# A change to a kernel

A Trainium2 kernel in Tile for eight cores. Each change is traced through the code before it is run; then its result is given, and at the end why.

## The inputs

From the reference program:

~~~python
kernel_name = 'mk_adaln_d1_jaxref_r8_351b4a'
~~~

The reference program's inputs, by name, type and shape, before any split over the cores:

~~~text
L0_attn_x: bfloat16 [4, 512, 128]
L0_attn_Wq: bfloat16 [128, 128]
L0_attn_bq: bfloat16 [128]
L0_attn_Wk: bfloat16 [128, 128]
L0_attn_bk: bfloat16 [128]
L0_attn_Wv: bfloat16 [128, 128]
L0_attn_bv: bfloat16 [128]
L0_attn_Wo: bfloat16 [128, 128]
L0_attn_bo: bfloat16 [128]
L0_attn_Wrf: bfloat16 [1, 16, 8, 64]
L0_ffn_Wqkv: bfloat16 [6, 128, 3072]
L0_ffn_q_scale: bfloat16 [6, 64]
L0_ffn_k_scale: bfloat16 [6, 64]
L0_ffn_Wo: bfloat16 [6, 1024, 128]
L0_ffn_ln_g: bfloat16 [6, 128]
L0_ffn_ln_b: bfloat16 [6, 128]
L0_ffn_W1: bfloat16 [6, 128, 682]
L0_ffn_b1: bfloat16 [6, 682]
L0_ffn_W2: bfloat16 [6, 341, 128]
L0_ffn_b2: bfloat16 [6, 128]
L0_c: bfloat16 [4, 128]
L0_wmod: bfloat16 [128, 768]
~~~

## The kernel

This version passes the check below. Parts that the changes do not touch are left out, as marked.

~~~python
import ml_dtypes
import numpy as np
import concourse.bass as bass
import concourse.tile as tile
from concourse import mybir
F32 = mybir.dt.float32
BF16 = mybir.dt.bfloat16
ALU = mybir.AluOpType
ACT = mybir.ActivationFunctionType
L = 6
H = 16
T = 256
HB = 34
W = T + HB
NK = T + 33
EPS_LN = 1e-5
INNER = 341
RG = [list(range(8))]
def input_shard_spec():
    return {}
def _tables():
    f = np.arange(32)
# ... lines 23 to 25 left out
    def tab(t, sign):
        t = np.asarray(t, np.float64)
        ang = t[None, :] * inv[:, None]
        s = sc[:, None] ** (sign * (t - 111.0)[None, :] / 16.0)
        r = np.stack([np.cos(ang) * s, -np.sin(ang) * s, np.sin(ang) * s], 1)
        return np.tile(r, (4, 1, 1))
    own = np.concatenate([tab(np.arange(256), 1), tab(np.arange(256), -1)], 1)
    halo = np.concatenate([tab(np.arange(-33, 2), -1), tab([0, 1], 1)], 2)
    return (2.0 ** 12 * np.concatenate([own.reshape(128, -1), halo.reshape(128, -1)], 1)).astype(np.float32)
def _masks():
    m = np.zeros((2, 32, 128), np.float32)
    i = np.arange(32)[:, None]
    a = np.arange(64)[None, :]
    m[:, :, 0:64] = np.where((a >= i) & (a <= i + 32), 0.0, -1e30)
    m[0, 0, 64:96] = -1e30
    return np.tile(m, (1, 4, 1))
def _fallback_tables():
    h = 2.0 * np.arange(32)
    inv = 1.0 / 10000.0 ** (h / 64.0)
    sc = (h + 0.4 * 64) / (1.4 * 64)
    def tab(t, sign):
        t = np.asarray(t, np.float64)[:, None]
        s = sc[None, :] ** (sign * (t - 48.0) / 16.0)
        return np.stack([np.cos(t * inv) * s, np.sin(t * inv) * s], 1)
    own = np.concatenate([tab(np.arange(128), 1), tab(np.arange(128), -1)], 1)
    i = np.arange(128)[:, None, None]
    j = np.arange(160)[None, None, :] - 32
    tile_ = np.arange(4)[None, :, None]
    m = np.where((j <= i) & (j >= i - 32) & (j + 128 * tile_ >= 0), 0.0, -1e30)
    return own.astype(np.float32), tab(np.arange(-32, 0), -1).astype(np.float32), m.astype(np.float32)
def _consts():
    c = {}
    c["ident"] = np.eye(128, dtype=np.float32)
    p = np.arange(128)[:, None]
    m = np.arange(128)[None, :]
    c["b32"] = (p // 32 == m // 32).astype(np.float32)
    c["den"] = np.ones((128, 128), np.float32)
    c["sel"] = (np.arange(128)[:, None] // 64 == np.arange(2)[None, :]).astype(np.float32)
    col = np.arange(128)[None, :]
    c["ti"] = (col % 32 == p % 32).astype(np.float32)
    c["te"] = ((col % 64 < 32) & (p % 32 == 0)).astype(np.float32)
    c["mean"] = np.full((128, 128), 1.0 / 128, np.float32)
    c["cen"] = (np.eye(128) - 1.0 / 128).astype(np.float32)
    bm = np.zeros((128, 16), np.float32)
    for p in range(128):
        bm[p, p // 8] = 1.0
    c["bmask"] = bm
    hm = np.zeros((128, 8, 128), np.float32)
    for cc in range(8):
        for p in range(128):
            hd = 2 * cc + p // 64
            hm[p, cc, hd * 8:hd * 8 + 8] = 1.0
    c["hmask"] = hm.reshape(128, 1024)
    bo = np.zeros((128, 128), np.float32)
    bo[:64, :64] = 1.0
    bo[64:, 64:] = 1.0
# ... lines 82 to 87 left out
    return np.concatenate([c[n] for n in names], 1), offs
def kernel(tc, ins, outs):
# ... lines 90 to 93 left out
    with es:
        cp = es.enter_context(tc.tile_pool(name="cp", bufs=1))
        e2 = contextlib.ExitStack()
        wk = e2.enter_context(tc.tile_pool(name="wk", bufs=2))
        wk3 = e2.enter_context(tc.tile_pool(name="wk3", bufs=3))
        ps = e2.enter_context(tc.tile_pool(name="ps", bufs=1, space=bass.MemoryType.PSUM))
        def bankA():
            return ps.tile([128, 512], F32, name="bankA", bufs=2)
        def bankM():
            return ps.tile([128, 512], F32, name="bankM", bufs=2)
        bS = ps.tile([128, 2, 512], F32, name="bS")
        bO = ps.tile([128, 2, 512], F32, name="bO")
        V = nc.vector
        class _Act:
            def __init__(self):
                self.pre = None
                self.seen = []
            def _dep(self, inst, to):
                tc.add_manual_dep(inst.ins, to.ins.name, mybir.DependencyInfo(mybir.DependencyClass.NoSync, mybir.DependencyReason.DATA), reason="function set order")
            def load(self, name):
                p = nc.scalar.preload_act_table_set(name)
                for i in self.seen:
                    self._dep(p, i)
                self.pre, self.seen = p, []
            def _run(self, i, func=None):
                if func in (ACT.Square, ACT.Identity, ACT.Copy):
                    return i
                if self.pre is not None:
                    self._dep(i, self.pre)
                self.seen.append(i)
                return i
            def activation(self, **kw):
                return self._run(nc.scalar.activation(**kw), kw["func"])
            def copy(self, **kw):
                return self._run(nc.scalar.copy(**kw), ACT.Copy)
        S = _Act()
        G = nc.gpsimd
        MM = nc.tensor.matmul
# ... lines 132 to 134 left out
        x4 = cp.tile([128, 4, 128], BF16, name="x4")
        x_d = ins["L0_attn_x"].rearrange("b s d -> (b s) d")
        nc.sync.dma_start(out=x4[:, 0:2, :], in_=x_d[bass.ds(slot * 256 + (1 - half) * 256, 256), :].rearrange("(j p) d -> p j d", p=128))
        nc.sync.dma_start(out=x4[:, 2:4, :], in_=x_d[bass.ds(slot * 256 + half * 256, 256), :].rearrange("(j p) d -> p j d", p=128))
        cn, co = _consts()
        cdram = nc.inline_tensor(cn.astype(ml_dtypes.bfloat16))
        cbf = cp.tile([128, cn.shape[1]], BF16, name="cbf")
        nc.scalar.dma_start(out=cbf[:], in_=cdram[:, :])
        def C(n):
            o, w = co[n]
            return cbf[:, o:o + w]
        ident = C("ident")
        b32 = C("b32")
        den = C("den")
        ti, te = C("ti"), C("te")
        hmask = C("hmask").rearrange("p (g m) -> p g m", g=8)
        def load(name, shape, ap, eng=None):
            t = cp.tile(shape, BF16, name=name)
            (eng or nc.sync).dma_start(out=t[:], in_=ap)
            return t
        cvec = load("cvec", [128, 1], ins["L0_c"][bass.ds(pid // 2, 1), :].rearrange("o p -> p o"), nc.gpsimd)
        wmod = load("wmod", [128, 768], ins["L0_wmod"][:, :], nc.scalar)
        wa = cp.tile([128, 4, 128], BF16, name="wa")
        for j, n in enumerate(("Wq", "Wk", "Wv", "Wo")):
            nc.sync.dma_start(out=wa[:, j, :], in_=ins["L0_attn_" + n][:, :])
        wrf = load("wrf", [128, 64], ins["L0_attn_Wrf"][0].rearrange("h d f -> (h d) f"))
        rows4 = cp.tile([4, 128], BF16, name="rows4")
        for j, n in enumerate(("bq", "bk", "bv", "bo")):
            nc.sync.dma_start(out=rows4[j:j + 1, :], in_=ins["L0_attn_" + n].rearrange("(o p) -> o p", o=1))
        bvrow = load("bvrow", [1, 128], ins["L0_attn_bv"].rearrange("(o p) -> o p", o=1))
        md = nc.inline_tensor(_masks().astype(ml_dtypes.bfloat16))
        mask = cp.tile([128, 128], BF16, name="mask")
        nc.gpsimd.dma_start(out=mask[:], in_=md[bass.ds(half, 1), :, :].rearrange("o p q -> p (o q)"))
        fl = np.zeros((2, 128, 1), np.float32)
        fl[1] = 1.0
        fd = nc.inline_tensor(fl)
        flag = cp.tile([128, 1], F32, name="flag")
        nc.gpsimd.dma_start(out=flag[:], in_=fd[bass.ds(half, 1), :, :].rearrange("o p q -> p (o q)"))
        r6 = cp.tile([6, 128 * 3 + 682], BF16, name="r6")
        o = 0
        ro = {}
        for n, w in (("ln_g", 128), ("ln_b", 128), ("b2", 128), ("b1", 682)):
            nc.sync.dma_start(out=r6[:, o:o + w], in_=ins["L0_ffn_" + n][:, :])
            ro[n] = o
            o += w
        qs6 = cp.tile([6, 2, 64], BF16, name="qs6")
        for qk, n in enumerate(("q_scale", "k_scale")):
            nc.sync.dma_start(out=qs6[:, qk, :], in_=ins["L0_ffn_" + n][:, :])
        td = nc.inline_tensor(_tables())
        tabf = cp.tile([128, 6 * 256 + 3 * 37], F32, name="tabf")
        wqkv = cp.tile([128, L, 3072], BF16, name="wqkv")
        wo = cp.tile([128, L, 8, 128], BF16, name="wo")
        w1 = cp.tile([128, L, 682], BF16, name="w1")
        w2 = cp.tile([128, L, 3, 128], BF16, name="w2")
        for l in range(L):
            nc.sync.dma_start(out=wqkv[:, l, :], in_=ins["L0_ffn_Wqkv"][l])
            if l == 0:
                nc.sync.dma_start(out=tabf[:], in_=td[:, :])
            nc.sync.dma_start(out=w1[:, l, :], in_=ins["L0_ffn_W1"][l])
            nc.sync.dma_start(out=wo[:, l], in_=ins["L0_ffn_Wo"][l].rearrange("(c r) d -> r c d", r=128))
            nc.sync.dma_start(out=w2[:, l, 0:2, :], in_=ins["L0_ffn_W2"][l, 0:256].rearrange("(c r) d -> r c d", r=128))
            nc.sync.dma_start(out=w2[0:85, l, 2, :], in_=ins["L0_ffn_W2"][l, 256:341])
        tab = tabf[:, 0:1536].rearrange("p (a b) -> p a b", a=6)
        tabh = tabf[:, 1536:].rearrange("p (a b) -> p a b", a=3)
        Vz = [cp.tile([128, 4, 1024], BF16, name="Vz0")]
        epsc = cp.tile([128, 1], F32, name="epsc")
        V.memset(epsc[:], EPS_LN)
        tiny = cp.tile([128, 1], F32, name="tiny")
        V.memset(tiny[:], 2.0 ** -64)
        SET = "natural_log_exp_and_others"
# ... lines 205 to 230 left out
        hT = cp.tile([128, 512], BF16, name="hT")
        xT = cp.tile([128, W], F32, name="xT")
        ph = bankA()
        px = bankA()
        mv = cp.tile([128, 4, V.BN_AGGR_DIM], F32, name="mv")
        lg = cp.tile([128, 4], F32, name="lg")
        rs = cp.tile([128, 4], F32, name="rs")
        for j in range(4):
            sn = wk.tile([128, V.BN_STATS_DIM], F32, name="sn")
# ... lines 240 to 243 left out
        for j in range(4):
            xn = wk.tile([128, 128], BF16, name="xn")
# ... lines 246 to 248 left out
        mod, modp, gg = modulation(cvec, lambda sh, dt, n: cp.tile(sh, dt, name=n), bankM())
# ... lines 250 to 255 left out
        wT = cp.tile([128, 4, 128], BF16, name="wT")
        V.tensor_copy(out=wT[:], in_=wps[:].rearrange("p (a b) -> p a b", a=4))
        aps_ = bankM()
        MM(aps_[:, 0:4], lhsT=rows4[:], rhs=ident[0:4, 0:4], start=True, stop=True)
        veca = cp.tile([128, 4], F32, name="veca")
        V.tensor_copy(out=veca[:], in_=aps_[:, 0:4])
        onesr = cp.tile([1, 128], BF16, name="onesr")
        V.memset(onesr[:], 1.0)
        MM(aps_[:, 128:256], lhsT=onesr[:], rhs=bvrow[:], start=True, stop=True)
        bvr = cp.tile([128, 128], F32, name="bvr")
        V.tensor_copy(out=bvr[:], in_=aps_[:, 128:256])
        gbo = cp.tile([128, 1], F32, name="gbo")
        V.tensor_tensor(out=gbo[:], in0=veca[:, 3:4], in1=ga, op=ALU.mult)
        V.tensor_scalar(out=xT[:], in0=px[:, 222:512], scalar1=gbo[:], scalar2=None, op0=ALU.add)
        big = wk.tile([128, 8192], BF16, name="big", bufs=1)
        wbd = big[:, 4096:5120].rearrange("p (a b) -> p a b", a=16)
        bmask = C("bmask")
        V.tensor_tensor(out=wbd, in0=wrf[:].unsqueeze(1).to_broadcast([128, 16, 64]),
                        in1=bmask.unsqueeze(2).to_broadcast([128, 16, 64]), op=ALU.mult)
# ... lines 275 to 277 left out
        kT = cp.tile([128, 512], BF16, name="kT")
        V.tensor_scalar(out=kT[:], in0=kps[:], scalar1=veca[:, 1:2], scalar2=None, op0=ALU.add)
        ksq = cp.tile([128, 512], BF16, name="ksq")
# ... lines 281 to 284 left out
        va = cp.tile([128, 4, 144], BF16, name="va")
# ... lines 286 to 289 left out
        vt = cp.tile([128, 4, 128], BF16, name="vt")
        V.tensor_tensor(out=vt[:], in0=vp[:].rearrange("p (a b) -> p a b", a=4), in1=bvr[:].unsqueeze(1).to_broadcast([128, 4, 128]), op=ALU.add)
        V.tensor_tensor(out=va[:, :, 0:128].rearrange("p a (h d) -> p a h d", h=16), in0=vt[:].rearrange("p a (h d) -> p a h d", h=16),
                        in1=va[:, :, 128:144].unsqueeze(3).to_broadcast([128, 4, 16, 8]), op=ALU.mult)
# ... lines 294 to 301 left out
        qT = cp.tile([128, W], BF16, name="qT")
        V.tensor_scalar(out=qT[:], in0=qps[:, 0:W], scalar1=veca[:, 0:1], scalar2=None, op0=ALU.add)
        vps = bankA()
        col = 0
# ... lines 306 to 310 left out
        CH = [(0, 128), (128, 128), (256, 85)]
# ... lines 312 to 317 left out
        vec = cp.tile([128, col], F32, name="vec")
        b1c = place["b1", 0, 0]
        V.tensor_copy(out=vec[:, 0:b1c], in_=vps[:, 0:b1c])
        lnb16 = cp.tile([128, 6], BF16, name="lnb16")
        V.tensor_copy(out=lnb16[:], in_=vps[:, place["ln_b"]:place["ln_b"] + 6])
        def b1v(t):
            return t[:, b1c:b1c + 36].rearrange("p (a c l) -> p a c l", a=2, c=3)
# ... lines 325 to 327 left out
        qr6 = cp.tile([6, 2, 2, 4, 32], BF16, name="qr6")
        for qk in range(2):
            V.tensor_copy(out=qr6[:, qk], in_=qs6[:, qk, :].rearrange("p (x f) -> p x f", x=2).unsqueeze(2).to_broadcast([6, 2, 4, 32]))
        sps = bankA()
        for qk in range(2):
            for X in range(2):
                MM(sps[:, (qk * 2 + X) * 6:(qk * 2 + X) * 6 + 6], lhsT=qr6[:, qk, X].rearrange("p h f -> p (h f)"), rhs=ident[0:6, 0:6], start=True, stop=True)
        scal = cp.tile([128, L, 2, 2], F32, name="scal")
        V.tensor_copy(out=scal[:], in_=sps[:, 0:24].rearrange("p (k x l) -> p l k x", k=2, x=2))
        def vcol(key, l):
            return vec[:, place[key] + l: place[key] + l + 1]
        D = cp.tile([128, 8], F32, name="D")
        Db = cp.tile([128, 8], BF16, name="Db")
        nbd = big[:, 6144:7168].rearrange("p (a b) -> p a b", a=8)
        dbd = big[:, 7168:8192].rearrange("p (a b) -> p a b", a=8)
        phi = wk.tile([128, 8, W], BF16, name="phi", tag="KR")
# ... lines 344 to 354 left out
        V.tensor_copy(out=Db[:], in_=D[:])
# ... lines 356 to 364 left out
        rza = cp.tile([128, 1], F32, name="rza")
        V.reciprocal(out=rza[:], in_=za[:, 0:1])
        zfs = cp.tile([128, W], F32, name="zfs")
        V.tensor_scalar(out=rza[:], in0=rza[:], scalar1=2.0 ** -24, scalar2=None, op0=ALU.mult)
        V.tensor_scalar(out=zfs[:], in0=zf[:, 0:W], scalar1=1e-6 * 2.0 ** -24, scalar2=None, op0=ALU.mult)
        V.scalar_tensor_tensor(out=zfs[:], in0=dn[:, 0:W], scalar=rza[:], in1=zfs[:], op0=ALU.mult, op1=ALU.add)
        S.activation(out=zfs[:], in_=zfs[:], func=ACT.Ln)
        rdn = cp.tile([128, W], F32, name="rdn")
        S.activation(out=rdn[:], in_=zfs[:], func=ACT.Exp, scale=-1.0)
        ctx = cp.tile([128, W], BF16, name="ctx")
        V.scalar_tensor_tensor(out=ctx[:], in0=nm[:, 0:W], scalar=rza[:], in1=rdn[:], op0=ALU.mult, op1=ALU.mult)
        op_ = bankA()
        MM(op_[:, 0:W], lhsT=wT[:, 3, :], rhs=ctx[:], start=True, stop=True)
        AXX = mybir.AxisListType.X
        def chk_a():
            w2s = cp.tile([128, 64], BF16, name="w2s")
            G.tensor_tensor(out=w2s[:], in0=wrf[:], in1=wrf[:], op=ALU.mult)
            wn = bankM()
            MM(wn[0:64, 0:16], lhsT=w2s[:], rhs=C("bmask"), start=True, stop=True)
            mxs = cp.tile([128, 3], F32, name="mxs")
            V.memset(mxs[:], 0.0)
            V.tensor_reduce(out=mxs[:, 0:1], in_=va[:, :, 128:144], axis=mybir.AxisListType.XY, op=ALU.min)
            V.tensor_reduce(out=mxs[0:64, 1:2], in_=wn[0:64, 0:16], axis=AXX, op=ALU.max)
            V.tensor_reduce(out=mxs[:, 2:3], in_=zfc[:], axis=AXX, op=ALU.max, apply_absolute_value=True)
            ok = cp.tile([128, 1], F32, name="ok")
            V.tensor_scalar(out=ok[:], in0=mxs[:, 0:1], scalar1=9e-27, scalar2=None, op0=ALU.is_ge)
            V.scalar_tensor_tensor(out=ok[:], in0=mxs[:, 1:2], scalar=53.0, in1=ok[:], op0=ALU.is_le, op1=ALU.mult)
            V.scalar_tensor_tensor(out=ok[:], in0=mxs[:, 2:3], scalar=42.6, in1=ok[:], op0=ALU.is_le, op1=ALU.mult)
            V.scalar_tensor_tensor(out=ok[:], in0=zac[:], scalar=1e9, in1=ok[:], op0=ALU.is_le, op1=ALU.mult)
            V.scalar_tensor_tensor(out=ok[:], in0=zac[:], scalar=1e-9, in1=ok[:], op0=ALU.is_ge, op1=ALU.mult)
            return ok
        zfc = cp.tile([128, W], F32, name="zfc")
        S.activation(out=zfc[:], in_=zf[:, 0:W], func=ACT.Ln, scale=2.0 ** -24)
        zac = cp.tile([128, 1], F32, name="zac")
        V.tensor_copy(out=zac[:], in_=za[:, 0:1])
        x1b = cp.tile([128, W], BF16, name="x1b")
        V.scalar_tensor_tensor(out=x1b[:], in0=op_[:, 0:W], scalar=ga, in1=xT[:], op0=ALU.mult, op1=ALU.add)
        x1 = cp.tile([128, W], F32, name="x1")
        V.scalar_tensor_tensor(out=x1[:], in0=op_[:, 0:W], scalar=ga, in1=xT[:], op0=ALU.mult, op1=ALU.add)
        def lnorm(src, src_bf, n, out_fn):
# ... lines 405 to 408 left out
            sq = wk.tile([128, W], BF16, name="sqln")
            S.activation(out=sq[:, 0:n], in_=cps[:, 0:n], func=ACT.Square)
            xc = wk.tile([128, W], F32, name="xc", bufs=1)
# ... lines 412 to 414 left out
            rstd = wk.tile([128, W], F32, name="rstd", bufs=1)
            S.activation(out=rstd[:, 0:n], in_=cps[:, 0:n], func=ACT.Exp, scale=-0.5)
            out_fn(xc[:, 0:n], rstd[:, 0:n])
        ysh = cp.tile([128, T + 1], F32, name="ysh")
        ysb = wk.tile([128, W], BF16, name="ysb")
        V.memset(ysh[0:64, T:T + 1], 0.0)
        V.memset(ysb[0:64, W - 1:W], 0.0)
        sbf = cp.tile([128, 1], F32, name="sbf")
        V.tensor_tensor(out=sbf[:], in0=flag[:], in1=sb, op=ALU.mult)
        def fin0(xc, rstd):
            t_ = wk.tile([128, W], F32, name="t_", bufs=1)
            V.scalar_tensor_tensor(out=t_[:], in0=xc, scalar=cb, in1=rstd, op0=ALU.mult, op1=ALU.mult)
            V.tensor_scalar(out=ysb[0:64, 33:W - 1], in0=t_[0:64, HB:W], scalar1=sb[0:64], scalar2=None, op0=ALU.add)
            V.tensor_scalar(out=ysb[64:128, HB:W], in0=t_[64:128, HB:W], scalar1=sb[64:128], scalar2=None, op0=ALU.add)
            V.tensor_scalar(out=t_[:, 0:HB], in0=t_[:, 0:HB], scalar1=flag[:], scalar2=sbf[:], op0=ALU.mult, op1=ALU.add)
            G.tensor_copy(out=ysb[0:64, 0:33], in_=t_[0:64, 1:HB])
            G.tensor_copy(out=ysb[64:128, 0:HB], in_=t_[64:128, 0:HB])
            S.activation(out=ysh[0:64, 0:T], in_=t_[0:64, HB:W], func=ACT.Identity, bias=sb[0:64])
            S.activation(out=ysh[64:128, 1:T + 1], in_=t_[64:128, HB:W], func=ACT.Identity, bias=sb[64:128])
        lnorm(x1[:], x1b[:], W, fin0)
        b1f = cp.tile([128, 36], F32, name="b1f")
        def b1prep(l):
            bp = bankM()
            for part in range(2):
                for ci, (c0, cw) in enumerate(CH):
                    k = part * 3 + ci
                    MM(bp[0:cw, k:k + 1], lhsT=w1[:, l, part * INNER + c0: part * INNER + c0 + cw], rhs=lnb16[:, l:l + 1], start=True, stop=True)
            bo_ = b1f[:, l * 6:l * 6 + 6].rearrange("p (a c) -> p a c", a=2)
            bi_ = bp[:, 0:6].rearrange("p (a c) -> p a c", a=2)
            V.tensor_tensor(out=bo_[:, :, 0:2], in0=bi_[:, :, 0:2], in1=b1v(vec)[:, :, 0:2, l], op=ALU.add)
            V.tensor_tensor(out=bo_[0:85, :, 2], in0=bi_[0:85, :, 2], in1=b1v(vec)[0:85, :, 2, l], op=ALU.add)
        GSET = "gelu_and_others"
        Vz.append(cp.tile([128, 4, 1024], BF16, name="Vz1"))
        st = [dict() for _ in range(L + 1)]
        st[0]["ysb"] = ysb
        x1g = cp.tile([128, T], F32, name="x1g")
        gb2 = cp.tile([128, 1], F32, name="gb2")
        xo = cp.tile([128, T], BF16, name="xo")
        mine = [cp.tile([128, 256], BF16, name="mine0"), cp.tile([128, 128], BF16, name="mine1")]
        every = [None, None]
        def finish(c, fin):
# ... lines 456 to 468 left out
            if c == 1:
                ev = wk.tile([128, 8, w], BF16, name="ev", tag="KR")[:]
# ... lines 471 to 480 left out
        def prep(l):
            E = V if l == 0 else G
            wp = wk.tile([128, 2, 4, 2, 128], BF16, name="wp")
            tl = wk.tile([128, 2, 4, 256], BF16, name="tl")
            th_ = wk.tile([128, 4, 37], BF16, name="th_")
            for qk in (1, 0):
                for X in range(2):
                    E.tensor_copy(out=wp[:, qk, :, X, :].rearrange("p g (h f) -> p g h f", h=4),
                                  in_=wqkv[:, l, qk * 1024:(qk + 1) * 1024].rearrange("p (g h x f) -> p g h x f", g=4, h=4, x=2)[:, :, :, X, :])
            for qk in (1, 0):
                sX = scal[:, l, qk, :].unsqueeze(2)
                sR = scal[:, l, qk, ::-1].unsqueeze(2)
                G.tensor_tensor(out=tl[:, qk, 0:2, :], in0=tab[:, qk * 3:qk * 3 + 1, :].to_broadcast([128, 2, 256]), in1=sX.to_broadcast([128, 2, 256]), op=ALU.mult)
                G.tensor_tensor(out=tl[:, qk, 2:4, :], in0=tab[:, qk * 3 + 1:qk * 3 + 3, :], in1=sR.to_broadcast([128, 2, 256]), op=ALU.mult)
                h0, hn = (0, 35) if qk else (35, 2)
                G.tensor_tensor(out=th_[:, 0:2, h0:h0 + hn], in0=tabh[:, 0:1, h0:h0 + hn].to_broadcast([128, 2, hn]), in1=sX.to_broadcast([128, 2, hn]), op=ALU.mult)
                G.tensor_tensor(out=th_[:, 2:4, h0:h0 + hn], in0=tabh[:, 1:3, h0:h0 + hn], in1=sR.to_broadcast([128, 2, hn]), op=ALU.mult)
            d = st[l]
            d["wp"], d["tl"], d["th"] = wp, tl, th_
            d["KR"] = wk.tile([128, 4, 2, NK], BF16, name="KR", tag="KR")
            d["QR"] = wk.tile([128, 4, 2, T], BF16, name="QR")
        TC = [(2, 128), (130, 126)]
        FC = [(0, 129), (129, 127)]
        def QK(l, c, gp, qk):
            d = st[l]
            t0, n = TC[c]
            pa = bankA()
            pv = pa[:].rearrange("p (x t) -> p x t", x=2)[:, :, 0:2 * n]
            for gi in range(2):
                for X in range(2):
                    MM(pv[:, X, gi * n:(gi + 1) * n], lhsT=d["wp"][:, qk, gp * 2 + gi, X, :], rhs=d["ysb"][:, 33 + t0:33 + t0 + n], start=True, stop=True)
            raw = wk3.tile([128, 2, 256], BF16, name="raw")
            S.copy(out=raw[:, :, 0:2 * n], in_=pv)
            sq = wk3.tile([128, 2, 256], BF16, name="sq")
            V.tensor_tensor(out=sq[:, :, 0:2 * n], in0=raw[:, :, 0:2 * n], in1=raw[:, :, 0:2 * n], op=ALU.mult)
            nps = bankM()
            nv = nps[:, 0:2 * n]
            for X in range(2):
                MM(nv, lhsT=b32, rhs=sq[:, X, 0:2 * n], start=(X == 0), stop=(X == 1))
            S.activation(out=nv, in_=nv, func=ACT.Ln, scale=2.0 ** 24, bias=tiny[:])
            rr = wk3.tile([128, 256], BF16, name="rr")
            S.activation(out=rr[:, 0:2 * n], in_=nv, func=ACT.Exp, scale=-0.5)
            V.tensor_scalar(out=rr[:, 0:2 * n], in0=rr[:, 0:2 * n], scalar1=1e12 * 2.0 ** -12, scalar2=None, op0=ALU.min)
            p1 = wk3.tile([128, 2, 256], BF16, name="p1")
            p2 = wk3.tile([128, 2, 256], BF16, name="p2")
            def v4(t):
                return t[:, :, 0:2 * n].rearrange("p x (g t) -> p x g t", g=2)
            dst = d["KR"][:, gp * 2:gp * 2 + 2, :, 33 + t0:33 + t0 + n] if qk else d["QR"][:, gp * 2:gp * 2 + 2, :, t0:t0 + n]
            tb = d["tl"][:, qk, :, t0:t0 + n]
            (G if qk else V).tensor_tensor(out=v4(p1), in0=v4(raw), in1=tb[:, 0:2, :].unsqueeze(2).to_broadcast([128, 2, 2, n]), op=ALU.mult)
            V.tensor_tensor(out=v4(p2), in0=v4(raw[:, ::-1, :]), in1=tb[:, 2:4, :].unsqueeze(2).to_broadcast([128, 2, 2, n]), op=ALU.mult)
            V.tensor_tensor(out=p2[:, :, 0:2 * n], in0=p1[:, :, 0:2 * n], in1=p2[:, :, 0:2 * n], op=ALU.add)
            V.tensor_tensor(out=dst.rearrange("p g x t -> p x g t"), in0=v4(p2),
                            in1=rr[:, 0:2 * n].rearrange("p (g t) -> p g t", g=2).unsqueeze(1).to_broadcast([128, 2, 2, n]), op=ALU.mult)
        def VV(l, b, hh, eng):
            pv = bankA()
            for par in range(2):
                k0 = 1 + 32 * (2 * b + par)
                MM(pv[par * 64:par * 64 + 64, :], lhsT=st[l]["ysb"][:, k0:k0 + 64], rhs=wqkv[:, l, 2048 + hh * 512:2048 + (hh + 1) * 512],
                   start=True, stop=True, tile_position=(0, par * 64))
            dst = Vz[l % 2][:, b, hh * 512:(hh + 1) * 512]
            if eng:
                V.tensor_copy(out=dst, in_=pv[:])
            else:
                S.copy(out=dst, in_=pv[:])
        def HL(l):
            d = st[l]
            yb = d["ysb"]
            ph_ = bankA()
            for c in range(8):
                MM(ph_[:, c * 37:c * 37 + 35], lhsT=d["wp"][:, 1, c // 2, c % 2, :], rhs=yb[:, 0:35], start=True, stop=True)
                MM(ph_[:, c * 37 + 35:c * 37 + 37], lhsT=d["wp"][:, 0, c // 2, c % 2, :], rhs=yb[:, 33:35], start=True, stop=True)
            pv = ph_[:, 0:296].rearrange("p (g x t) -> p g x t", g=4, x=2)
            sqh = wk.tile([128, 4, 2, 37], BF16, name="sqh")
            S.activation(out=sqh[:], in_=pv, func=ACT.Square)
            nph = bankM()
            nv = nph[:, 0:148].rearrange("p (g t) -> p g t", g=4)
            for X in range(2):
                MM(nv, lhsT=b32, rhs=sqh[:, :, X, :], start=(X == 0), stop=(X == 1))
            lnh = wk.tile([128, 4, 37], F32, name="lnh")
            S.activation(out=lnh[:], in_=nv, func=ACT.Ln, scale=2.0 ** 24, bias=tiny[:])
            rh = wk.tile([128, 4, 37], BF16, name="rh")
            S.activation(out=rh[:], in_=lnh[:], func=ACT.Exp, scale=-0.5)
            kh = wk.tile([128, 4, 2, 37], BF16, name="kh")
            for X in range(2):
                V.scalar_tensor_tensor(out=kh[:, :, X, :], in0=rh[:], scalar=1e12 * 2.0 ** -12, in1=pv[:, :, X, :], op0=ALU.min, op1=ALU.mult)
            h1 = wk.tile([128, 4, 2, 37], BF16, name="h1")
            h2 = wk.tile([128, 4, 2, 37], BF16, name="h2")
            V.tensor_tensor(out=h1[:], in0=kh[:], in1=d["th"][:, 0:2, :].unsqueeze(1).to_broadcast([128, 4, 2, 37]), op=ALU.mult)
            V.tensor_tensor(out=h2[:], in0=kh[:, :, ::-1, :], in1=d["th"][:, 2:4, :].unsqueeze(1).to_broadcast([128, 4, 2, 37]), op=ALU.mult)
            V.tensor_tensor(out=d["KR"][:, :, :, 0:35], in0=h1[:, :, :, 0:35], in1=h2[:, :, :, 0:35], op=ALU.add)
            V.tensor_tensor(out=d["QR"][:, :, :, 0:2], in0=h1[:, :, :, 35:37], in1=h2[:, :, :, 35:37], op=ALU.add)
        def AS(l, c, gp, pr):
            d = st[l]
            h0 = pr * 256
            last = st[0].get("lastS")
            for par in range(2):
                for e in range(2):
                    r = slice((2 * pr + e) * 32, (2 * pr + e) * 32 + 32)
                    m_ = MM(bS[par * 64:par * 64 + 64, e, h0:h0 + 128], lhsT=mask[r, 0:64], rhs=ti[r, :], start=True, stop=False, skip_group_check=True,
                            tile_position=((2 * pr + e) * 32, par * 64))
                    if last is not None:
                        tc.add_manual_dep(m_.ins, last.ins.name, mybir.DependencyInfo(mybir.DependencyClass.NoSync, mybir.DependencyReason.DATA), reason="bank flags")
            if c == 0:
                for e in range(2):
                    r = slice((2 * pr + e) * 32, (2 * pr + e) * 32 + 32)
                    MM(bS[0:64, e, h0:h0 + 128], lhsT=mask[r, 64:128], rhs=te[r, :], start=False, stop=False, skip_group_check=True, tile_position=((2 * pr + e) * 32, 0))
            for gi in range(2):
                for j in range(2):
                    for X in range(2):
                        for par in range(2):
                            for e in range(2):
                                hp = 2 * pr + e
                                r = slice(hp * 32, hp * 32 + 32)
                                t0 = c * 128 + j * 64 + par * 32
                                o_ = h0 + gi * 64 + j * 32
                                m_ = MM(bS[par * 64:par * 64 + 64, e, o_:o_ + 32], lhsT=d["KR"][r, gp * 2 + gi, X, 1 + t0:65 + t0],
                                        rhs=d["QR"][r, gp * 2 + gi, X, t0:32 + t0], start=False, stop=(X == 1), skip_group_check=True, tile_position=(hp * 32, par * 64))
            st[0]["lastS"] = m_
            pt = wk3.tile([128, 2, 128], BF16, name="pt")
            S.activation(out=pt[:], in_=bS[:, :, h0:h0 + 128], func=ACT.Exp, scale=8.0)
            d["pt", c, gp, pr] = pt
        def AR(l, c, gp, pr):
            d = st[l]
            pt = d["pt", c, gp, pr]
            if gp == 0 and pr == 0:
                d["on", c] = wk.tile([128, 2, 4, 128], BF16, name="on")
            h0 = pr * 256
            for par in range(2):
                for e in range(2):
                    MM(bO[e * 64:e * 64 + 64, par, h0 + 128:h0 + 256], lhsT=den[par * 64:par * 64 + 64, 0:64], rhs=pt[par * 64:par * 64 + 64, e, :],
                       start=True, stop=True, tile_position=(par * 64, e * 64))
            for gi in range(2):
                for j in range(2):
                    for par in range(2):
                        for e in range(2):
                            hd = (gp * 2 + gi) * 4 + pr * 2 + e
                            o_ = gi * 64 + j * 32
                            MM(bO[e * 64:e * 64 + 64, par, h0 + o_:h0 + o_ + 32], lhsT=Vz[l % 2][par * 64:par * 64 + 64, 2 * c + j, hd * 64:hd * 64 + 64],
                               rhs=pt[par * 64:par * 64 + 64, e, o_:o_ + 32], start=True, stop=True, tile_position=(par * 64, e * 64))
            dn_ = bO[:, :, h0 + 128:h0 + 256]
            u = l * 8 + c * 4 + gp * 2 + pr
            for e in range(2):
                m_ = MM(bS[:, e, 128 + 2 * u:130 + 2 * u], lhsT=pt[:, e, :], rhs=C("sel"), start=True, stop=True, skip_group_check=True)
                tc.add_manual_dep(m_.ins, st[0]["lastS"].ins.name, mybir.DependencyInfo(mybir.DependencyClass.NoSync, mybir.DependencyReason.DATA), reason="bank flags")
            st[0]["lastS"] = m_
            S.activation(out=dn_, in_=dn_, func=ACT.Ln)
            rd = wk.tile([128, 2, 128], BF16, name="rd")
            S.activation(out=rd[:], in_=dn_, func=ACT.Exp, scale=-1.0)
            V.tensor_tensor(out=d["on", c][:, pr, gp * 2:gp * 2 + 2, :].rearrange("p g (j r t) -> p r (g j) t", j=2, r=2),
                            in0=bO[:, :, h0:h0 + 128].rearrange("p r (g t) -> p r g t", g=4),
                            in1=rd[:].rearrange("p r (g t) -> p r g t", g=4), op=ALU.mult)
        def FFa(l, c):
            d = st[l]
            n = 128
            t0 = c * 128
            on = d["on", c]
            ap_ = bankM()
            for k in range(8):
                MM(ap_[:, 0:n], lhsT=wo[:, l, k, :], rhs=on[:, k % 2, k // 2, :], start=(k == 0), stop=(k == 7))
            o_ = 0
            V.tensor_tensor(out=ysh[64:128, t0 + 1:t0 + 129], in0=ap_[64:128, o_:o_ + 128], in1=ysh[64:128, t0 + 1:t0 + 129], op=ALU.add)
            V.tensor_tensor(out=ysh[0:64, t0:t0 + 128], in0=ap_[0:64, o_:o_ + 128], in1=ysh[0:64, t0:t0 + 128], op=ALU.add)
            if c == 1:
                mx = wk.tile([128, 16], BF16, name="mx")
                G.memset(mx[:], 0.0)
                G.tensor_copy(out=mx[64:128, 0:1], in_=ysh[64:128, 256:257])
                mr = wk.tile([128, 8, 16], BF16, name="mr")
                with tc.collective(replica_groups=RG, shared_outs=[mr[:]], sems=1) as cc:
                    (recv,) = cc.sems
                    inc = cc.remote_dma_broadcast_einops(mr[:], mx[:], remote_sem=recv, repeat="R p f -> S p R f")
                    cc.wait_inc(recv, inc, acquire=[mr[:]])
                G.tensor_scalar(out=ysh[64:128, 0:1], in0=mr[64:128, bass.ds(slot, 1), 0:1].rearrange("p o f -> p (o f)"), scalar1=flag[64:128], scalar2=None, op0=ALU.mult)
            f0, fn = FC[c]
            y2 = wk.tile([128, 129], BF16, name="y2")
            V.tensor_copy(out=y2[:, 0:fn], in_=ysh[:, f0:f0 + fn])
            if l == L - 1:
                tl_ = slice(f0, f0 + fn)
                V.scalar_tensor_tensor(out=x1g[0:64, tl_], in0=ysh[0:64, tl_], scalar=gb[0:64], in1=x1g[0:64, tl_], op0=ALU.mult, op1=ALU.add)
                V.scalar_tensor_tensor(out=x1g[64:128, tl_], in0=ysh[64:128, f0 + 1:f0 + fn + 1], scalar=gb[64:128], in1=x1g[64:128, tl_], op0=ALU.mult, op1=ALU.add)
            xh = wk.tile([128, 129], BF16, name="xhf")
            d["xh", c] = xh
            def fin1(xc, rstd):
                V.scalar_tensor_tensor(out=xh[:, 0:fn], in0=xc, scalar=vcol("ln_g", l), in1=rstd, op0=ALU.mult, op1=ALU.mult)
            lnorm(ysh[:, f0:f0 + fn], y2[:, 0:fn], fn, fin1)
            if l == L - 1:
                mm = wk.tile([128, 2], F32, name="mm")
                d0, d1 = (0, 16 * L - 16) if c == 1 else (16 * L - 16, 16 * L)
                dall = bS[:, :, 128 + d0:128 + d1]
                V.tensor_reduce(out=mm[:, 0:1], in_=dall, axis=mybir.AxisListType.XY, op=ALU.max)
                V.tensor_reduce(out=mm[:, 1:2], in_=dall, axis=mybir.AxisListType.XY, op=ALU.min)
                V.scalar_tensor_tensor(out=okA[:], in0=mm[:, 0:1], scalar=2.0 ** 60, in1=okA[:], op0=ALU.is_le, op1=ALU.mult)
                V.scalar_tensor_tensor(out=okA[:], in0=mm[:, 1:2], scalar=2.0 ** -60, in1=okA[:], op0=ALU.is_ge, op1=ALU.mult)
                if c == 0:
                    V.tensor_scalar(out=fmine[:, 0:1], in0=okA[:], scalar1=-1.0, scalar2=1.0, op0=ALU.mult, op1=ALU.add)
                    with tc.collective(replica_groups=RG, shared_outs=[fall[:]], sems=1) as cc:
                        (recv,) = cc.sems
                        inc = cc.remote_dma_broadcast_einops(fall[:], fmine[:], remote_sem=recv, repeat="R p f -> S p R f")
                        cc.wait_inc(recv, inc, acquire=[fall[:]])
        def FFb(l, c):
            d = st[l]
            t0, n = FC[c]
            xh = d["xh", c]
            S.load(GSET)
            pg = bankA()
            pa = bankA()
            for ci, (c0, cw) in enumerate(CH):
                MM(pg[0:cw, ci * n:(ci + 1) * n], lhsT=w1[:, l, INNER + c0:INNER + c0 + cw], rhs=xh[:, 0:n], start=True, stop=True)
            for ci, (c0, cw) in enumerate(CH):
                MM(pa[0:cw, ci * n:(ci + 1) * n], lhsT=w1[:, l, c0:c0 + cw], rhs=xh[:, 0:n], start=True, stop=True)
            ags = []
            for ci, (c0, cw) in enumerate(CH):
                ge = wk3.tile([128, 129], F32, name="ge")
                S.activation(out=ge[0:cw, 0:n], in_=pg[0:cw, ci * n:(ci + 1) * n], func=ACT.Gelu, bias=b1f[0:cw, l * 6 + 3 + ci:l * 6 + 4 + ci])
                ag = wk3.tile([128, 129], BF16, name="ag")
                V.scalar_tensor_tensor(out=ag[0:cw, 0:n], in0=pa[0:cw, ci * n:(ci + 1) * n], scalar=b1f[0:cw, l * 6 + ci:l * 6 + 1 + ci], in1=ge[0:cw, 0:n], op0=ALU.add, op1=ALU.mult)
                ags.append(ag)
            fin = bankM()[:, 0:n]
            for ci, (c0, cw) in enumerate(CH):
                MM(fin, lhsT=w2[0:cw, l, ci, :], rhs=ags[ci][0:cw, 0:n], start=(ci == 0), stop=(ci == 2))
            if l < L - 1 or c == 1:
                S.load(SET)
            if l == L - 1:
                finish(c, fin)
                return
            b2c = vcol("b2", l)
            V.scalar_tensor_tensor(out=ysh[64:128, t0 + 1:t0 + n + 1], in0=fin[64:128, :], scalar=b2c[64:128], in1=ysh[64:128, t0 + 1:t0 + n + 1], op0=ALU.add, op1=ALU.add)
            V.scalar_tensor_tensor(out=ysh[0:64, t0:t0 + n], in0=fin[0:64, :], scalar=b2c[0:64], in1=ysh[0:64, t0:t0 + n], op0=ALU.add, op1=ALU.add)
            if c == 1:
                st[l + 1]["ysb"] = wk.tile([128, W], BF16, name="ysb")
            yb = st[l + 1]["ysb"]
            if c == 0:
                V.tensor_copy(out=yb[:, 34:163], in_=ysh[:, 1:130])
                G.tensor_copy(out=yb[0:64, 33:34], in_=ysh[0:64, 0:1])
            else:
                V.tensor_copy(out=yb[:, 163:290], in_=ysh[:, 130:257])
                hr = wk.tile([128, 8, 34], BF16, name="hr")
                d["hr"] = hr
                with tc.collective(replica_groups=RG, shared_outs=[hr[:]], sems=1) as cc:
                    (recv,) = cc.sems
                    inc = cc.remote_dma_broadcast_einops(hr[:], yb[:, 256:290], remote_sem=recv, repeat="R p f -> S p R f")
                    cc.wait_inc(recv, inc, acquire=[hr[:]])
                hsl = hr[:, bass.ds(slot, 1), :].rearrange("p o f -> p (o f)")
                G.tensor_scalar(out=yb[:, 0:33], in0=hsl[:, 0:33], scalar1=flag[:], scalar2=None, op0=ALU.mult)
                G.tensor_scalar(out=yb[64:128, 33:34], in0=hsl[64:128, 33:34], scalar1=flag[64:128], scalar2=None, op0=ALU.mult)
        prep(0)
        V.tensor_tensor(out=gb2[:], in0=gb, in1=vcol("b2", L - 1), op=ALU.mult)
        G.tensor_scalar(out=x1g[:], in0=x1[:, HB:W], scalar1=gb2[:], scalar2=None, op0=ALU.add)
        G.memset(mine[0][:], 0.0)
        fmine = cp.tile([128, 16], BF16, name="fmine")
        fall = cp.tile([128, 8, 16], BF16, name="fall")
        G.memset(fmine[:], 0.0)
        G.memset(mine[1][:], 0.0)
        for qk in (1, 0):
            QK(0, 1, 0, qk)
        QK(0, 1, 1, 1)
        QK(0, 1, 1, 0)
        VV(0, 3, 0, 0)
        VV(0, 3, 1, 1)
        for l in range(L):
            nx = l + 1 < L
            QK(l, 0, 0, 1)
            QK(l, 0, 0, 0)
            VV(l, 2, 0, 0)
            VV(l, 2, 1, 0)
            AS(l, 1, 0, 0)
            QK(l, 0, 1, 1)
            AS(l, 1, 0, 1)
            AR(l, 1, 0, 0)
            QK(l, 0, 1, 0)
            AR(l, 1, 0, 1)
            AS(l, 1, 1, 0)
            VV(l, 1, 0, 0)
            HL(l)
            AS(l, 1, 1, 1)
            AR(l, 1, 1, 0)
            VV(l, 1, 1, 0)
            AS(l, 0, 0, 0)
            AR(l, 1, 1, 1)
            VV(l, 0, 0, 0)
            VV(l, 0, 1, 1)
            AS(l, 0, 0, 1)
            if l == 0:
                b1prep(0)
            FFa(l, 1)
            AR(l, 0, 0, 0)
            AS(l, 0, 1, 0)
            AR(l, 0, 0, 1)
            FFb(l, 1)
            if l == 0:
                okA = chk_a()
            if nx:
                prep(l + 1)
                b1prep(l + 1)
            AS(l, 0, 1, 1)
            AR(l, 0, 1, 0)
            AR(l, 0, 1, 1)
            if nx:
                QK(l + 1, 1, 0, 1)
            FFa(l, 0)
            if nx:
                QK(l + 1, 1, 0, 0)
                QK(l + 1, 1, 1, 1)
            FFb(l, 0)
            if nx:
                QK(l + 1, 1, 1, 0)
            if nx:
                VV(l + 1, 3, 0, 0)
                VV(l + 1, 3, 1, 1)
        bps = bankM()
        MM(bps[0:1, 0:8], lhsT=C("den")[:, 0:1], rhs=fall[:, :, 0], start=True, stop=True)
        nbad = cp.tile([1, 1], mybir.dt.int32, name="nbad")
# ... lines 793 to 795 left out
        def fallback():
            fp = fs.enter_context(tc.tile_pool(name="fp", bufs=1))
            pf = fs.enter_context(tc.tile_pool(name="pf", bufs=1, space=bass.MemoryType.PSUM))
            A = nc.scalar
            XY = mybir.AxisListType.XY
            cnt = [0]
            def P():
                return pf.tile([128, 512], F32, name="fA", bufs=4)
            def P2():
                return pf.tile([128, 2, 512], F32, name="fB", bufs=2)
            def F(shape, dt=F32, name=None):
                cnt[0] += 1
                return fp.tile(shape, dt, name=name or "f%d" % cnt[0])
            def bc(ap, d, shape):
                return ap.unsqueeze(d).to_broadcast(shape)
# ... lines 811 to 849 left out
            def ln_fm(src, src_b, fn):
# ... lines 851 to 861 left out
                fn(xc, r)
            def rope(src, n, qk, Ct, St, dst):
                raw, t2, t3 = (t[0:n, :].rearrange("p (h d) -> p h d", h=16) for t in tmp)
                V.tensor_copy(out=raw, in_=src)
# ... lines 866 to 1003 left out
                def fin0_(xc, r):
                    V.scalar_tensor_tensor(out=xc[:], in0=xc[:], scalar=fcb, in1=r[:], op0=ALU.mult, op1=ALU.mult)
                    V.tensor_scalar(out=yf[0:64, 0:512], in0=xc[0:64], scalar1=fsb[0:64], scalar2=None, op0=ALU.add)
                    V.tensor_scalar(out=yf[64:128, 1:513], in0=xc[64:128], scalar1=fsb[64:128], scalar2=None, op0=ALU.add)
                    V.tensor_copy(out=yb[:, 32:545], in_=yf[:])
# ... lines 1009 to 1026 left out
                        def proj(cols, n, w0):
                            t = P2()
                            for hh in range(2):
                                MM(t[0:n, hh, :], lhsT=yi[:, cols], rhs=wl[:, w0 + hh * 512:w0 + (hh + 1) * 512], start=True, stop=True)
                            return t
# ... lines 1032 to 1086 left out
                    def finf(xc, r):
                        V.scalar_tensor_tensor(out=xhf_[:], in0=xc[:], scalar=lv[:, 0:1], in1=r[:], op0=ALU.mult, op1=ALU.mult)
# ... lines 1089 to 1126 left out
~~~

## The check

Each version is built for the chip and then run in the instruction-level simulator with its race detector on. The run must end, and the outputs must be finite and agree with the reference within bounds. A version can fail by a data race, a semaphore race, a deadlock, NaN or inf, wrong values, a read of memory that it has not written, or a refusal by the build. The simulator fills memory that was never written with NaN and refuses most reads of bytes that still belong to an earlier tile. Tile gives a tile its slot at its first write; tiles of one tag take their slots in the order in which the code first writes them, while other ready work may be reordered; a deadlock over slots is found when the kernel is built. The race detector takes semaphore waits and drains, with what follows from them, as order. Queue order serves between TensorE's matmuls and transposes, except in the row-tile case below; on another engine it does not order a compute instruction's write after an earlier compute instruction's read, whatever the distance. It also counts as data races, when nothing orders them, two engines on one PSUM bank and 32-partition quadrant, reads included; two matmuls from different row tiles of one tiling mode into one bank and quadrant; and two Pool instructions in which different Q7 cores both read or both write the same 16 partitions, the cores being counted from each operand's start partition. A wait on an engine's compute instruction covers its earlier compute instructions. Most reads of SBUF or PSUM bytes last written under another tensor's name are refused, padding included.

## Change 1, to the kernel above

~~~diff
--- before.py
+++ after.py
@@ -33,11 +33,12 @@
     halo = np.concatenate([tab(np.arange(-33, 2), -1), tab([0, 1], 1)], 2)
     return (2.0 ** 12 * np.concatenate([own.reshape(128, -1), halo.reshape(128, -1)], 1)).astype(np.float32)
 def _masks():
-    m = np.zeros((2, 32, 128), np.float32)
+    m = np.zeros((2, 32, 192), np.float32)
     i = np.arange(32)[:, None]
     a = np.arange(64)[None, :]
     m[:, :, 0:64] = np.where((a >= i) & (a <= i + 32), 0.0, -1e30)
-    m[0, 0, 64:96] = -1e30
+    m[:, :, 64:128] = m[:, :, 0:64]
+    m[0, 0, 128:160] = -1e30
     return np.tile(m, (1, 4, 1))
 def _fallback_tables():
     h = 2.0 * np.arange(32)
@@ -63,7 +64,7 @@
     c["sel"] = (np.arange(128)[:, None] // 64 == np.arange(2)[None, :]).astype(np.float32)
     col = np.arange(128)[None, :]
     c["ti"] = (col % 32 == p % 32).astype(np.float32)
-    c["te"] = ((col % 64 < 32) & (p % 32 == 0)).astype(np.float32)
+    c["te"] = (0 * col + (p % 32 == 0)).astype(np.float32)
     c["mean"] = np.full((128, 128), 1.0 / 128, np.float32)
     c["cen"] = (np.eye(128) - 1.0 / 128).astype(np.float32)
     bm = np.zeros((128, 16), np.float32)
@@ -163,7 +164,7 @@
             nc.sync.dma_start(out=rows4[j:j + 1, :], in_=ins["L0_attn_" + n].rearrange("(o p) -> o p", o=1))
         bvrow = load("bvrow", [1, 128], ins["L0_attn_bv"].rearrange("(o p) -> o p", o=1))
         md = nc.inline_tensor(_masks().astype(ml_dtypes.bfloat16))
-        mask = cp.tile([128, 128], BF16, name="mask")
+        mask = cp.tile([128, 192], BF16, name="mask")
         nc.gpsimd.dma_start(out=mask[:], in_=md[bass.ds(half, 1), :, :].rearrange("o p q -> p (o q)"))
         fl = np.zeros((2, 128, 1), np.float32)
         fl[1] = 1.0
@@ -570,56 +571,51 @@
             V.tensor_tensor(out=h2[:], in0=kh[:, :, ::-1, :], in1=d["th"][:, 2:4, :].unsqueeze(1).to_broadcast([128, 4, 2, 37]), op=ALU.mult)
             V.tensor_tensor(out=d["KR"][:, :, :, 0:35], in0=h1[:, :, :, 0:35], in1=h2[:, :, :, 0:35], op=ALU.add)
             V.tensor_tensor(out=d["QR"][:, :, :, 0:2], in0=h1[:, :, :, 35:37], in1=h2[:, :, :, 35:37], op=ALU.add)
-        def AS(l, c, gp, pr):
+        def AS(l, b, pr):
             d = st[l]
             h0 = pr * 256
             last = st[0].get("lastS")
-            for par in range(2):
-                for e in range(2):
-                    r = slice((2 * pr + e) * 32, (2 * pr + e) * 32 + 32)
-                    m_ = MM(bS[par * 64:par * 64 + 64, e, h0:h0 + 128], lhsT=mask[r, 0:64], rhs=ti[r, :], start=True, stop=False, skip_group_check=True,
-                            tile_position=((2 * pr + e) * 32, par * 64))
-                    if last is not None:
-                        tc.add_manual_dep(m_.ins, last.ins.name, mybir.DependencyInfo(mybir.DependencyClass.NoSync, mybir.DependencyReason.DATA), reason="bank flags")
-            if c == 0:
-                for e in range(2):
-                    r = slice((2 * pr + e) * 32, (2 * pr + e) * 32 + 32)
-                    MM(bS[0:64, e, h0:h0 + 128], lhsT=mask[r, 64:128], rhs=te[r, :], start=False, stop=False, skip_group_check=True, tile_position=((2 * pr + e) * 32, 0))
-            for gi in range(2):
-                for j in range(2):
-                    for X in range(2):
-                        for par in range(2):
-                            for e in range(2):
-                                hp = 2 * pr + e
-                                r = slice(hp * 32, hp * 32 + 32)
-                                t0 = c * 128 + j * 64 + par * 32
-                                o_ = h0 + gi * 64 + j * 32
-                                m_ = MM(bS[par * 64:par * 64 + 64, e, o_:o_ + 32], lhsT=d["KR"][r, gp * 2 + gi, X, 1 + t0:65 + t0],
-                                        rhs=d["QR"][r, gp * 2 + gi, X, t0:32 + t0], start=False, stop=(X == 1), skip_group_check=True, tile_position=(hp * 32, par * 64))
+            for e in range(2):
+                r = slice((2 * pr + e) * 32, (2 * pr + e) * 32 + 32)
+                m_ = MM(bS[:, e, h0:h0 + 128], lhsT=mask[r, 0:128], rhs=ti[r, :], start=True, stop=False, skip_group_check=True, tile_position=((2 * pr + e) * 32, 0))
+                if last is not None:
+                    tc.add_manual_dep(m_.ins, last.ins.name, mybir.DependencyInfo(mybir.DependencyClass.NoSync, mybir.DependencyReason.DATA), reason="bank flags")
+                if b == 0:
+                    MM(bS[0:64, e, h0:h0 + 128], lhsT=mask[r, 128:192], rhs=te[r, :], start=False, stop=False, skip_group_check=True, tile_position=((2 * pr + e) * 32, 0))
+            for g in range(4):
+                for X in range(2):
+                    for par in range(2):
+                        for e in range(2):
+                            hp = 2 * pr + e
+                            r = slice(hp * 32, hp * 32 + 32)
+                            t0 = b * 64 + par * 32
+                            o_ = h0 + g * 32
+                            m_ = MM(bS[par * 64:par * 64 + 64, e, o_:o_ + 32], lhsT=d["KR"][r, g, X, 1 + t0:65 + t0],
+                                    rhs=d["QR"][r, g, X, t0:32 + t0], start=False, stop=(X == 1), skip_group_check=True, tile_position=(hp * 32, par * 64))
             st[0]["lastS"] = m_
             pt = wk3.tile([128, 2, 128], BF16, name="pt")
             S.activation(out=pt[:], in_=bS[:, :, h0:h0 + 128], func=ACT.Exp, scale=8.0)
-            d["pt", c, gp, pr] = pt
-        def AR(l, c, gp, pr):
+            d["pt", b, pr] = pt
+        def AR(l, b, pr):
             d = st[l]
-            pt = d["pt", c, gp, pr]
-            if gp == 0 and pr == 0:
+            pt = d["pt", b, pr]
+            c, j = b // 2, b % 2
+            if ("on", c) not in d:
                 d["on", c] = wk.tile([128, 2, 4, 128], BF16, name="on")
             h0 = pr * 256
             for par in range(2):
                 for e in range(2):
                     MM(bO[e * 64:e * 64 + 64, par, h0 + 128:h0 + 256], lhsT=den[par * 64:par * 64 + 64, 0:64], rhs=pt[par * 64:par * 64 + 64, e, :],
                        start=True, stop=True, tile_position=(par * 64, e * 64))
-            for gi in range(2):
-                for j in range(2):
-                    for par in range(2):
-                        for e in range(2):
-                            hd = (gp * 2 + gi) * 4 + pr * 2 + e
-                            o_ = gi * 64 + j * 32
-                            MM(bO[e * 64:e * 64 + 64, par, h0 + o_:h0 + o_ + 32], lhsT=Vz[l % 2][par * 64:par * 64 + 64, 2 * c + j, hd * 64:hd * 64 + 64],
-                               rhs=pt[par * 64:par * 64 + 64, e, o_:o_ + 32], start=True, stop=True, tile_position=(par * 64, e * 64))
+            for g in range(4):
+                for par in range(2):
+                    for e in range(2):
+                        hd = g * 4 + pr * 2 + e
+                        o_ = g * 32
+                        MM(bO[e * 64:e * 64 + 64, par, h0 + o_:h0 + o_ + 32], lhsT=Vz[l % 2][par * 64:par * 64 + 64, b, hd * 64:hd * 64 + 64],
+                           rhs=pt[par * 64:par * 64 + 64, e, o_:o_ + 32], start=True, stop=True, tile_position=(par * 64, e * 64))
             dn_ = bO[:, :, h0 + 128:h0 + 256]
-            u = l * 8 + c * 4 + gp * 2 + pr
+            u = l * 8 + b * 2 + pr
             for e in range(2):
                 m_ = MM(bS[:, e, 128 + 2 * u:130 + 2 * u], lhsT=pt[:, e, :], rhs=C("sel"), start=True, stop=True, skip_group_check=True)
                 tc.add_manual_dep(m_.ins, st[0]["lastS"].ins.name, mybir.DependencyInfo(mybir.DependencyClass.NoSync, mybir.DependencyReason.DATA), reason="bank flags")
@@ -627,7 +623,7 @@
             S.activation(out=dn_, in_=dn_, func=ACT.Ln)
             rd = wk.tile([128, 2, 128], BF16, name="rd")
             S.activation(out=rd[:], in_=dn_, func=ACT.Exp, scale=-1.0)
-            V.tensor_tensor(out=d["on", c][:, pr, gp * 2:gp * 2 + 2, :].rearrange("p g (j r t) -> p r (g j) t", j=2, r=2),
+            V.tensor_tensor(out=d["on", c][:, pr].rearrange("p g (j r t) -> p j r g t", j=2, r=2)[:, j],
                             in0=bO[:, :, h0:h0 + 128].rearrange("p r (g t) -> p r g t", g=4),
                             in1=rd[:].rearrange("p r (g t) -> p r g t", g=4), op=ALU.mult)
         def FFa(l, c):
@@ -731,50 +727,49 @@
         fall = cp.tile([128, 8, 16], BF16, name="fall")
         G.memset(fmine[:], 0.0)
         G.memset(mine[1][:], 0.0)
-        for qk in (1, 0):
-            QK(0, 1, 0, qk)
-        QK(0, 1, 1, 1)
-        QK(0, 1, 1, 0)
+        for gp in range(2):
+            QK(0, 1, gp, 1)
+            QK(0, 1, gp, 0)
         VV(0, 3, 0, 0)
         VV(0, 3, 1, 1)
         for l in range(L):
             nx = l + 1 < L
             QK(l, 0, 0, 1)
+            AS(l, 3, 0)
+            QK(l, 0, 1, 1)
+            AS(l, 3, 1)
+            AR(l, 3, 0)
             QK(l, 0, 0, 0)
             VV(l, 2, 0, 0)
+            AR(l, 3, 1)
+            QK(l, 0, 1, 0)
             VV(l, 2, 1, 0)
-            AS(l, 1, 0, 0)
-            QK(l, 0, 1, 1)
-            AS(l, 1, 0, 1)
-            AR(l, 1, 0, 0)
-            QK(l, 0, 1, 0)
-            AR(l, 1, 0, 1)
-            AS(l, 1, 1, 0)
+            AS(l, 2, 0)
+            AS(l, 2, 1)
+            AR(l, 2, 0)
             VV(l, 1, 0, 0)
+            AR(l, 2, 1)
+            AS(l, 1, 0)
+            VV(l, 1, 1, 1)
             HL(l)
-            AS(l, 1, 1, 1)
-            AR(l, 1, 1, 0)
-            VV(l, 1, 1, 0)
-            AS(l, 0, 0, 0)
-            AR(l, 1, 1, 1)
-            VV(l, 0, 0, 0)
-            VV(l, 0, 1, 1)
-            AS(l, 0, 0, 1)
+            AS(l, 1, 1)
             if l == 0:
                 b1prep(0)
             FFa(l, 1)
-            AR(l, 0, 0, 0)
-            AS(l, 0, 1, 0)
-            AR(l, 0, 0, 1)
+            AR(l, 1, 0)
+            VV(l, 0, 0, 0)
+            AR(l, 1, 1)
+            VV(l, 0, 1, 1)
+            AS(l, 0, 0)
             FFb(l, 1)
             if l == 0:
                 okA = chk_a()
             if nx:
                 prep(l + 1)
                 b1prep(l + 1)
-            AS(l, 0, 1, 1)
-            AR(l, 0, 1, 0)
-            AR(l, 0, 1, 1)
+            AS(l, 0, 1)
+            AR(l, 0, 0)
+            AR(l, 0, 1)
             if nx:
                 QK(l + 1, 1, 0, 1)
             FFa(l, 0)
@@ -784,7 +779,6 @@
             FFb(l, 0)
             if nx:
                 QK(l + 1, 1, 1, 0)
-            if nx:
                 VV(l + 1, 3, 0, 0)
                 VV(l + 1, 3, 1, 1)
         bps = bankM()
~~~

### Trace

1. Inventory, in diff order.
- `_masks`: width 128 becomes 192. The band is copied into columns 64:128 and the halo row moves to 128:160.
- `te`: now one on every column of rows p%32==0.
- `mask` tile: [128,192] BF16, 128 bytes more per partition.
- `AS(l,b,pr)`: one 64-query block, four head groups. It touches `bS` banks 0 and 1, `KR`, `QR`, and tag `pt` (3 slots).
- `AR(l,b,pr)`: touches `bO`, `Vz`, `on`, and counter columns `u` in `bS`.
- The `on` write is re-sliced with `[:, j]`.
- The schedule of QK, VV, AS, AR, HL, FFa and FFb is rewritten, and an `if nx` is merged.
- `_consts` is partly left out, but the changed lines are printed.

2. Constants. `np.tile(m, (1,4,1))` gives (2,128,192). The slice `md[bass.ds(half,1)]` rearranges to [128,192], which matches the tile. In `te`, `0 * col` is (1,128) and `p` is still the (128,1) array there, since the loop over `p` comes later. The result is (128,128), so the constant offsets do not move. Growth is small.

3. Do the mask products give the same values? With `mask[r,0:128]` and `ti[r,:]`, output row a of either 64-row half gets the band for query t%32, because both halves hold one pattern.
For b=0, `mask[r,128:192]` with `te` adds -1e30 to rows 0:32 of `bS[0:64]`, on all 128 columns. Columns are now g*32+t, all from block 0, and rows 0:64 are par 0. There t0=0, so key a is `KR` column 1+a, and a<32 is halo.
The old `te` limited this to j=0 columns because j=1 was another block, and that block no longer shares the tile. The values match. A doubled -1e30 stays finite and its exponential is 0.

4. Are the accumulation bits right? The mask matmul has `start=True` on `bS[:, e, h0:h0+128]`. By the Trainium skill's PSUM page it clears the bits of bank e in all four quadrants and sets those 128 columns. `te` and the scores follow with `start=False`, so they add. Columns 128..223 hold finished counters; only their bits are cleared, not their data.
Can a `sel` matmul with `start=True` fall inside an open group? `sel` writes banks 0 and 1 and is emitted after the latest AS's exp, which reads both banks on ScalarE. Tile serializes two engines on one bank, so `sel` follows that exp, which needs every score matmul of that AS. The next AS's masks carry the manual dependency on the last `sel`. Groups and counters therefore do not interleave.

5. Row tiles. Bank e receives row tile 2pr+e: bank 0 gets tiles 0 and 2, bank 1 gets tiles 1 and 3. `AS(l,2,0)` and `AS(l,2,1)` now stand back to back with no PE work in the code between them. Is there order between tile 0 and tile 2 in bank 0? Queue order would not do.
The first AS ends in `S.activation(out=pt[:], in_=bS[:, :, h0:h0 + 128]...)`, reading both banks on all partitions. The next AS's mask writes those banks from TensorE, so it waits for that exp, which waited for all matmuls before it. Semaphores order the pair. Inside one AS each bank sees one row tile, mask, `te` and scores alike, so queue order serves. The 32-row by 128-column mask tile starts at array row 32*hp and column 0, matching operand partitions 32*hp and output partition 0.

6. Score indices.
- b=3: t0=192 and 224, `QR` 192:256, `KR` 193:289, and NK is 289, in bounds.
- b=2: t0=128 and 160, `QR` 128:192, `KR` 129:225.
- b=0: `KR` 1:97, `QR` 0:64.

`QK` c=1 writes `QR` 130:256 and `KR` 163:289; c=0 writes `QR` 2:130 and `KR` 35:163; `HL` writes `KR` 0:35 and `QR` 0:2.

7. Is each column written first?
- `AS(l,3,*)` needs only c=1 data: four QK calls before the loop for l=0, and four at the end of the previous layer otherwise.
- `AS(l,2,0)` follows all four c=0 QK calls.
- `AS(l,1,0)` stands before `HL`, but reads `KR` from 65 and `QR` from 64, outside what `HL` writes.
- `AS(l,0,0)` follows `HL`.

8. Values in AR. `Vz[..., b, hd*64...]` with hd=g*4+pr*2+e spans both halves. VV(l,3) precedes the layer, both VV(l,2) precede `AR(l,2,0)`, both VV(l,1) precede `AR(l,1,0)`, and both VV(l,0) precede `AR(l,0,0)`. In `bO`, bank par is fed only from row tile par, for denominators and values and for both pr. The ScalarE and VectorE accesses there are bank-serialized against TensorE.

9. `on`. `d["on", c][:, pr]` is [128,4,128], and the rearrangement with `[:, j]` gives [128,2,4,32]. Both inputs are [128,2,4,32] in r,g,t order, as `bO` holds par, then g*32+t. The token in the chunk is j*64+r*32+t, correct for block 2c+j. `FFa` uses `on[:, k % 2, k // 2]` with k=2g+pr, which fits heads 2k and 2k+1. Blocks 3 and 2 with both pr fill `on` for c=1 before `FFa(l,1)`; blocks 1 and 0 fill c=0 before `FFa(l,0)`. The test `("on", c) not in d` allocates once per chunk.

10. Counters. u=l*8+b*2+pr runs 0..47 once each, in columns 128..223, clear of scores at 0:128 and 256:384. `FFa(5,1)` reads u 0..39 (layers 0 to 4). `FFa(5,0)` reads 40..47 after `AR(5,0,1)`. All are written first.

11. Slots. `pt` never has more than two live: AS(3,0), AS(3,1) then their ARs; the same for b=2 and b=1; AS(0,0) stays live through `FFb(l,1)` and AS(0,1) joins it. Three slots suffice. `on` has two slots; AR(l+1,3,0) needs the one released by `FFa(l,1)`, emitted earlier. Could `S.load(GSET)` close a cycle? It depends on earlier activations only, including AS(0,0)'s exp, whose inputs are all earlier; later SET functions wait for the next load. No backward edge appears. `KR` and `QR` for l+1 reuse slots last read in layer l-1.

12. Weighing. No fault was met. The riskiest new access is the back-to-back pair AS(l,2,0) and AS(l,2,1), with different row tiles in the same banks; the exp reading `bS[:, :, h0:h0 + 128]` between them orders it. The next riskiest is AS(l,1,0) ahead of `HL`, closed by its lowest `KR` column, 65. Some risk remains in the builder's handling of the 32x128 tile. The forecast is that the version passes.

Verdict before the run: it passes the check (chance of passing: 86 in 100).

### Result

The version passed the check.

## Why change 1 passed

A near version read memory that it had not written, or went out of bounds:

~~~text
concourse.bass_interp.WorkerFailure: Worker process crashed during simulation: 1 (exit code 1), 2 (exit code 1), 3 (exit code 1), 4 (exit code 1), 5 (exit code 1), 6 (exit code 1), 7 (exit code 1), 8 (exit code 1)
Worker 1 raised RuntimeError: Attempt to read data for sbuf tensor QR_563 (id: 93) accessed memory that's partially uninitialized
(The other workers' errors are in this exception's `raised`, and on stderr.)
~~~

From that version to this one:

~~~diff
--- before.py
+++ after.py
@@ -740,10 +740,10 @@
             AS(l, 3, 1)
             AR(l, 3, 0)
+            QK(l, 0, 0, 0)
             VV(l, 2, 0, 0)
+            AR(l, 3, 1)
+            QK(l, 0, 1, 0)
             VV(l, 2, 1, 0)
-            AR(l, 3, 1)
-            QK(l, 0, 0, 0)
             AS(l, 2, 0)
-            QK(l, 0, 1, 0)
             AS(l, 2, 1)
             AR(l, 2, 0)
~~~

`AS(l, b, pr)` now takes one 64-query block with all four head groups, where the old form took one group pair. It loops `for g in range(4)` and reads `rhs=d["QR"][r, g, X, t0:32 + t0]`. For b=2, t0 is 128 and 160, so it reads `QR` columns 128:192 in every group.

Chunk 1 of `QK` writes `QR` columns 130:256 and chunk 0 writes 2:130, each for one group pair. Columns 128 and 129 therefore come from chunk 0, and for groups 2 and 3 only `QK(l, 0, 1, 0)` writes them. Here both `QK(l, 0, 0, 0)` and `QK(l, 0, 1, 0)` stand before `AS(l, 2, 0)`.

The near version put `QK(l, 0, 1, 0)` between `AS(l, 2, 0)` and `AS(l, 2, 1)`. Its first of the two thus read two unwritten columns of groups 2 and 3, which fits the message that `QR_563` is "partially uninitialized". The message names the tensor, not the reading instruction, but in the printed code only `AS` reads `QR`, and in the near order no other call reads a column before its writer. The rule, that a read of unwritten memory fails, comes from the check.

Tile orders accesses from the sequence in which the code traces them, so a later write cannot serve an earlier read. The other close place is `AS(l, 1, 0)` before `HL(l)`: it reads `QR` from 64 and `KR` from 65, while `HL` writes only 0:2 and 0:35.

On a chip. No chip run of this version is shown, and a pass in the simulator leaves that open.

The trace in hindsight. The forecast was right. Steps 6 and 7 decided it: chunk 0 writes `QR` 2:130, block 2 reads 128:192, and "`AS(l,2,0)` follows all four c=0 QK calls" is exactly what the near version broke.

Step 4 says: "The next AS's masks carry the manual dependency on the last `sel`". That holds for each AS that follows an AR, always a pr=0 call. It leaves out the pr=1 calls: no AR stands between, so `lastS` is a score matmul of the pr=0 call, whose exp orders the two.

Step 3 is too wide: the -1e30 row is set only in `m[0]`, so where `half` is 1 the `te` product adds zero.

Step 11 is false for the first layer: "`KR` and `QR` for l+1 reuse slots last read in layer l-1". For l=0, `KR` reuses the slot of `phi`, which shares its tag, and `QR` takes its second, fresh slot.

The pass settles step 12's doubt about the builder and the 32x128 tile.

To carry over. When a change regroups a loop so that one call reads all head groups of a smaller token block, list which producer call writes each column of each group. Check the block that straddles a chunk boundary, here two columns of chunk 0 read by block 2.
